# A change to a kernel

A Trainium2 kernel in raw Bass. Each change is traced through the code before it is run; then its result is given, and at the end why.

## The inputs

The reference program's inputs, by name, type and shape:

~~~text
x: float32 [3125, 256]
src: int32 [50000]
dst: int32 [50000]
edge_attr_18: float32 [50000, 18]
edge_type_16: int32 [50000]
L0_gnn_Wqkv: float32 [256, 512]
L0_gnn_bqkv: float32 [512]
L0_gnn_Wk_rpe: float32 [18, 128]
L0_gnn_bk_rpe: float32 [128]
L0_gnn_Wq_rpe: float32 [18, 128]
L0_gnn_bq_rpe: float32 [128]
L1_gnn_relvectors: float32 [16, 256]
L1_gnn_w_ih: float32 [768, 256]
L1_gnn_w_hh: float32 [768, 256]
L1_gnn_b_ih: float32 [768]
L1_gnn_b_hh: float32 [768]
~~~

## The kernel

This version passes the check below. Parts that the changes do not touch are left out, as marked.

~~~python
from contextlib import ExitStack, contextmanager
import concourse.bass as bass
import numpy as np
from concourse import mybir
ALU = mybir.AluOpType
ACT = mybir.ActivationFunctionType
AX_X = mybir.AxisListType.X
F32 = mybir.dt.float32
BF16 = mybir.dt.bfloat16
I32 = mybir.dt.int32
P = 128
N, E = 3125, 50000
DIM, H, D, RP, NREL = 256, 16, 8, 18, 16
DH = H * D
NT = -(-N // P)
NPAD = NT * P
LAST = N - (NT - 1) * P
EP, EC = 125, 400
G = 8
TWO = 2 * G
# ... lines 21 to 26 stand in the diff
REC = 24
C_ONE, C_SRC, C_DST, C_TYPE, C_RANK = 18, 19, 20, 21, 22
# ... lines 29 to 34 stand in the diff
@contextmanager
def chunks(engine, count, body):
    with engine.Fori(0, count // body) as n:
        yield engine.snap(n * body)
# ... lines 39 to 45 left out
def makers(nc, ctx, stage):
# ... lines 47 to 50 left out
    def sem(name):
        sems.append(nc.alloc_semaphore(f"{stage}_{name}"))
        return sems[-1]
    ctx.callback(give_back)
    return (lambda name, shape, dt: ctx.enter_context(nc.sbuf_tensor(f"{stage}_{name}", shape, dt)),
            lambda name, shape, dt: ctx.enter_context(nc.psum_tensor(f"{stage}_{name}", shape, dt)), sem)
class Shared:
    pass
def constants(nc, s, sb):
# ... lines 60 to 62 left out
    s.before = sb("before", [P, P], F32)
    s.after = sb("after", [P, P], F32)
    s.ident = sb("ident", [P, P], F32)
# ... lines 66 to 71 stand in the diff
        sb, pb, sem = makers(nc, ctx, "constants")
        attr = s.tab[0:EP, :, :, :].rearrange("p a b c -> p (a b c)")[:, 0:2 * EC * RP].bitcast(F32)
        ints = [sb(f"ints{k}", [EP, EC], I32) for k in range(3)]
        tmp = [sb(f"shifted{k}", [EP, EC], I32) for k in range(4)]
        keysT = [sb(f"keysT{k}", [100, E // 100], I32) for k in range(2)]
        hiTi = [sb(f"hiTi{k}", [100, E // 100], I32) for k in range(2)]
# ... lines 78 to 85 left out
        loads, loaded_attr, loadedT = sem("loads"), sem("loaded_attr"), sem("loadedT")
        iotas, filled, base_done, dve_done = sem("iotas"), sem("filled"), sem("base_done"), sem("dve_done")
        next_in, flag_step, most_turned = sem("next_in"), sem("flag_step"), sem("most_turned")
        pads, hi_out, attr_done = sem("pads"), sem("hi_out"), sem("attr_done")
        with nc.Block() as block:
# ... lines 91 to 124 left out
            def _(pe):
                pe.wait_ge(flag_step, 4)
                pe.transpose(ps_most[0:1, 0:EP], most[:, :], s.ident[0:EP, 0:EP]).then_inc(most_turned, 1)
            @block.vector
            def _(dve):
                dve.memset(following[:, EC - 1:EC], N).then_inc(flag_step, 1)
                dve.memset(pad[:, :], 0.0).then_inc(base_done, 1)
                dve.wait_ge(base_done, 1)
                dve.memset(pad[:, DIM + DH + C_SRC:DIM + DH + C_SRC + 1], -1.0).then_inc(base_done, 1)
                dve.memset(pad[:, DIM + DH + C_DST:DIM + DH + C_DST + 1], -1.0).then_inc(base_done, 1)
                dve.memset(s.ones[:, :], 1.0).then_inc(dve_done, 1)
# ... lines 136 to 141 stand in the diff
                dve.tensor_copy(s.pcol[:, :], pcol_i[:, :]).then_inc(dve_done, 1)
                dve.wait_ge(filled, 4)
                dve.tensor_copy(s.ident_b[:, :], s.ident[:, :]).then_inc(dve_done, 1)
# ... lines 145 to 151 stand in the diff
                for k in range(2):
                    dve.tensor_scalar(tmp[2 * k][:, :], ints[k][:, :], 7, None, ALU.arith_shift_right).then_inc(dve_done, 1)
                    dve.tensor_scalar(tmp[2 * k + 1][:, :], ints[k][:, :], 127, None, ALU.bitwise_and).then_inc(dve_done, 1)
                    dve.tensor_copy(s.key[k][:, :], ints[k][:, :]).then_inc(dve_done, 1)
                for k, c in enumerate((C_SRC, C_DST, C_TYPE)):
# ... lines 157 to 163 stand in the diff
                dve.tensor_reduce(most[:, :], drop[:, :], AX_X, ALU.max).then_inc(flag_step, 1)
                dve.wait_ge(most_turned, 1)
# ... lines 166 to 169 left out
                for k in range(2):
                    dve.tensor_copy(s.hi[k][:, :], tmp[2 * k][:, :]).then_inc(dve_done, 1)
                    dve.tensor_copy(s.lo[k][:, :], tmp[2 * k + 1][:, :]).then_inc(dve_done, 1)
def stage_schedule(nc, s, k):
    with ExitStack() as ctx:
        sb, pb, sem = makers(nc, ctx, f"schedule{k}")
# ... lines 176 to 184 left out
        step = sem("step")
# ... lines 186 to 188 left out
        pre, pt, pst = psum[0][0:NT, 0:2], psum[1][:, 0:J], psum[2][:, 0:J]
# ... lines 190 to 192 left out
            def _(pool):
                pool.iota(iotaj_i[:, :], pattern=[[1, J]], base=0, channel_multiplier=0).then_inc(iota_made, 1)
            @block.tensor
            def _(pe):
                pe.wait_ge(step, 6)
                pe.matmul(pre, s.after[0:NT, 0:NT], small[:, 0:2], start=True, stop=True).then_inc(sums, 1)
                pe.wait_ge(step, 15)
                pe.matmul(pt, wide[:, 0, :], gone[:, :], start=True, stop=True).then_inc(sums, 1)
                pe.matmul(pst, wide[:, 1, :], gone[:, :], start=True, stop=True).then_inc(sums, 1)
# ... lines 202 to 204 left out
                def link(ins):
                    n[0] += 1
                    ins.then_inc(step, 1)
                    dve.wait_ge(step, n[0])
# ... lines 209 to 233 left out
def stage_count_project(nc, s, io):
    K = EC // NT
    with ExitStack() as ctx:
        sb, pb, sem = makers(nc, ctx, "count")
        hist = [pb(f"hist{k}", [P, 512], F32) for k in range(2)]
        ps = pb("proj", [P, 512], F32)
        Lr = [sb(f"Lr{k}", [EP, K, P], BF16) for k in range(2)]
        Hr = [sb(f"Hr{k}", [EP, K, NT], BF16) for k in range(2)]
        zero = sb("zero", [EP, P], BF16)
        xT = s.scores_or_h[:, 0:2 * NPAD].rearrange("p (a n) -> p a n", a=2)
# ... lines 244 to 252 stand in the diff
        lo_made = [sem(f"lo_made{k}") for k in range(2)]
        hi_made = [sem(f"hi_made{k}") for k in range(2)]
        zeroed, ended, kept, loads = sem("zeroed"), sem("ended"), sem("kept"), sem("loads")
        made, scaled, copied, x_cut = sem("made"), sem("scaled"), sem("copied"), sem("x_cut")
        wa_in, wa_cut, wa_placed = sem("wa_in"), sem("wa_cut"), sem("wa_placed")
        top, mid, sub1, sub2 = sem("top"), sem("mid"), sem("sub1"), sem("sub2")
        with nc.Block() as block:
            @block.sync
            def _(sp):
                for a in range(2):
# ... lines 263 to 265 left out
                    sp.dma_start(W[:, a, DIM:DIM + DH], w[:, DH:2 * DH]).then_inc(loads, 16)
                    sp.dma_start(W[:, a, DIM + DH:], w[:, 0:DH]).then_inc(loads, 16)
                sp.dma_start(b[:, 0:DIM], io["bqkv"][:, 2 * DH:]).then_inc(loads, 16)
                sp.dma_start(b[:, DIM:DIM + DH], io["bqkv"][:, DH:2 * DH]).then_inc(loads, 16)
                sp.dma_start(b[:, DIM + DH:], io["bqkv"][:, 0:DH]).then_inc(loads, 16)
                sp.wait_ge(zeroed, 3)
                for a in range(6):
                    for c, name in enumerate("qk"):
# ... lines 274 to 283 stand in the diff
                dve.memset(xT[:, :, N:NPAD], 0.0).then_inc(zeroed, 1)
                dve.memset(Wa[:, :], 0.0).then_inc(zeroed, 1)
                dve.sem_inc(made, 1)
                dve.wait_ge(loads, 16 * 11)
                dve.wait_ge(zeroed, 2)
# ... lines 289 to 329 left out
            def _(act):
                act.sem_inc(copied, 1)
                act.sem_inc(scaled, 1)
                with act.Fori(0, NT) as t:
                    act.wait_ge(made, t + 2)
                    act.wait_ge(sub1, t + 1)
                    act.activation(full[:, 0:384], ps[:, 0:384], ACT.Copy).then_inc(copied, 1)
                    act.activation(full[:, 384:512], ps[:, 384:512], ACT.Copy, scale=SCALE).then_inc(scaled, 1)
                    act.wait_ge(copied, t + 2)
                    act.wait_ge(scaled, t + 2)
# ... lines 340 to 349 stand in the diff
                pool.sem_inc(sub2, 1)
                with pool.Fori(0, NT) as t:
                    pool.wait_ge(top, t + 1)
                    pool.wait_ge(sub2, t + 1)
                    pool.tensor_tensor(rest[:, None, :], full[:, None, :], s.tab[:, bass.ds(t, 1), 0, :], ALU.subtract).then_inc(sub1, 1)
                    pool.wait_ge(mid, t + 1)
# ... lines 356 to 364 stand in the diff
        sb, pb, sem = makers(nc, ctx, f"rank{k}")
        hist = pb("hist", [P, 512], F32)
        look = [pb(f"look{a}", [P, 512], F32) for a in range(4)]
        Lr = sb("Lr", [EP, TWO, P], BF16)
# ... lines 369 to 375 left out
        snap = sb("snap", [NT, G, P], F32)
# ... lines 377 to 380 left out
        off_made, hT_made, snapped, looked, ranked = sem("off_made"), sem("hT_made"), sem("snapped"), sem("looked"), sem("ranked")
# ... lines 382 to 384 left out
            def _(sp):
                with when(sp, flag):
                    with chunks(sp, EC, TWO) as i:
                        for half in range(2):
                            g = i + half * G
                            sp.wait_ge(compared, g + G)
                            sp.dma_start(keyb[:, half, :, :], keyT[None, bass.ds(g, G), :].to_broadcast([P, G, EP])).then_inc(key_in[half], 16)
                            sp.wait_ge(hT_made, g + G)
                            sp.dma_start(hib[:, half, :, :], s.hiT2[k][None, bass.ds(g, G), :].to_broadcast([32, G, EP])).then_inc(hi_in[half], 16)
# ... lines 394 to 450 left out
                            def prepare(q):
                                dve.tensor_scalar(Lr[:, half * G + q, :], s.iota_b[0:EP, :], s.lo[k][:, bass.ds(g + q, 1)], None,
                                                  ALU.is_equal).then_inc(lo_made, 1)
                                dve.wait_ge(looked, g + q + 1 + G)
                                dve.scalar_tensor_tensor(out=same[:, q, :], in0=keyb[0:EP, half, q, :],
                                                         scalar=s.key[k][:, bass.ds(g + q, 1)], in1=s.after[0:EP, 0:EP],
                                                         op0=ALU.is_equal, op1=ALU.mult).then_inc(compared, 1)
# ... lines 458 to 474 left out
        sb, pb, sem = makers(nc, ctx, "sort_records")
        out = [sb(f"rec_out{q}", [EP, REC], F32) for q in range(G)]
        at = sb("rec_at", [EP, G], I32)
# ... lines 478 to 481 left out
            def _(dve):
                with when(dve, flag):
                    with chunks(dve, EC, G) as i:
                        for q in range(G):
                            dve.wait_ge(scattered[q], i * 2 + 16)
                            dve.tensor_copy(out[q][:, :], s.rec[:, bass.ds(i + q, 1), :]).then_inc(copied, 1)
                            dve.tensor_copy(at[:, q:q + 1], s.place[:, bass.ds(i + q, 1)]).then_inc(idx_copied, 1)
# ... lines 489 to 505 left out
        sb, pb, sem = makers(nc, ctx, "store_records")
        stored = sem("stored")
        with nc.Block() as block:
            @block.sync
            def _(sp):
                with when(sp, flag):
                    sp.dma_start(s.recs[0:E, :].rearrange("(p c) k -> p (c k)", p=EP),
                                 s.rec[:, :, :].rearrange("p c k -> p (c k)")).then_inc(stored, 16)
                    sp.wait_ge(stored, 16)
def stage_rows(nc, s):
    with ExitStack() as ctx:
        sb, pb, sem = makers(nc, ctx, "rows")
# ... lines 518 to 521 left out
        idx = sb("idx", [P, 2, G], I32)
# ... lines 523 to 529 left out
        valid_made, idxf_made, idx_made, src_kept = sem("valid_made"), sem("idxf_made"), sem("idx_made"), sem("src_kept")
        type_kept = sem("type_kept")
        oh_made, turned, ohT_made, fetched, evicted = sem("oh_made"), sem("turned"), sem("ohT_made"), sem("fetched"), sem("evicted")
# ... lines 533 to 535 left out
            def _(sp):
                first = [sp.alloc_register(f"rows_first{q}") for q in range(G)]
                with chunks(sp, J, TWO) as i:
                    for half in range(2):
                        g = i + half * G
                        sp.load(first, s.start_of[1][0:1, bass.ds(g, G)])
                        sp.wait_ge(rec_free, g + G)
                        for q in range(G):
                            at = sp.snap(first[q], min_val=0, max_val=E)
                            sp.dma_start(rec[:, half, q, :], s.recs[bass.ds(at, P), :]).then_inc(rec_in[half], 16)
# ... lines 546 to 603 left out
                        def turned_copy(q):
                            act.wait_ge(turned, g + q + 1 + G)
                            act.activation(ohT[:, q, :], psT[q % 2][:, 0:P], ACT.Copy).then_inc(ohT_made, 1)
# ... lines 607 to 632 left out
def stage_scores(nc, s, io):
    AHEAD = 2
    with ExitStack() as ctx:
        sb, pb, sem = makers(nc, ctx, "scores")
        psT = [pb(f"psT{a}", [P, 2 * 512], BF16) for a in range(4)]
        psQ = [pb(f"psQ{a}", [P, 512], F32) for a in range(4)]
# ... lines 639 to 642 left out
        turnedT = sb("turnedT", [P, G, 2 * P], BF16)
# ... lines 644 to 648 left out
        oh_made, turned, copied, fetched, keyed = sem("oh_made"), sem("turned"), sem("copied"), sem("fetched"), sem("keyed")
        multiplied, summed, cleared = sem("multiplied"), sem("summed"), sem("cleared")
        with nc.Block() as block:
            @block.sync
            def _(sp):
                first = [sp.alloc_register(f"score_first{q}") for q in range(G)]
                with chunks(sp, J, FOUR) as i:
                    for group in range(4):
                        g, half = i + group * G, group % 2
                        sp.load(first, s.start_of[0][0:1, bass.ds(g, G)])
                        sp.wait_ge(keyed, g + G)
                        for q in range(G):
                            at = sp.snap(first[q], min_val=0, max_val=E)
                            sp.dma_start(km[:, group, q, :], s.rows[bass.ds(at, P), DIM:ROW]).then_inc(km_in[group], 16)
# ... lines 663 to 721 left out
            def _(pe):
# ... lines 723 to 733 left out
                with chunks(pe, J, FOUR) as i:
                    for group in range(4):
                        g, half = i + group * G, group % 2
                        pe.load(tile, s.tile_of[0][0:1, bass.ds(g, G)])
                        for q in range(G):
# ... lines 739 to 741 left out
                                turn(g + G, 1 - half, q + AHEAD - G)
# ... lines 743 to 749 stand in the diff
                                last = pe.matmul(psQ[q // 2][:, at:at + DH], turnedT[:, q, 0:P],
                                                 s.tab[:, bass.ds(t, 1), a, DIM + DH:], start=False, stop=(a == 2),
                                                 skip_group_check=True)
                            last.then_inc(fetched, 1)
            @block.scalar
            def _(act):
                act.sem_inc(copied, 4)
                with chunks(act, J, G) as g:
                    for q in range(G):
                        act.wait_ge(turned, g + q + 1 + TWO)
                        act.wait_ge(fetched, g + q + 1)
                        act.activation(turnedT[:, q, :], psT[q % 4][:, 0:2 * P], ACT.Copy).then_inc(copied, 1)
NG = J // G
def stage_softmax(nc, s):
    L = NG * P
    with ExitStack() as ctx:
        sb, pb, sem = makers(nc, ctx, "softmax")
# ... lines 767 to 785 left out
        step, handed, pe_step, masked, key_rows = sem("step"), sem("handed"), sem("pe_step"), sem("masked"), sem("key_rows")
# ... lines 787 to 795 left out
                def link(ins):
                    n[0] += 1
                    ins.then_inc(step, 1)
                    dve.wait_ge(step, n[0])
# ... lines 800 to 924 left out
        sb, pb, sem = makers(nc, ctx, "attend")
# ... lines 926 to 930 left out
        weighted, copied, oh_made, summed, added, zeroed = (sem("weighted"), sem("copied"), sem("oh_made"),
                                                            sem("summed"), sem("added"), sem("zeroed"))
# ... lines 933 to 958 left out
            def _(act):
                with chunks(act, J, FOUR) as i:
                    for group in range(4):
                        g, half = i + group * G, group % 2
                        act.wait_ge(summed, g + G)
                        act.activation(msg[:, half, :, DIM:UW], s.score[:, bass.ds(g, G), :], ACT.Copy).then_inc(copied, G)
# ... lines 965 to 1000 left out
def stage_norm(nc, s, io):
    with ExitStack() as ctx:
        sb, pb, sem = makers(nc, ctx, "norm")
# ... lines 1004 to 1006 left out
        stats = sb("stats", [P, NT, 6], F32)
        mv = sb("mv", [P, NT, 2], F32)
        std = sb("std", [P, NT], F32)
        rstd = sb("rstd", [P, NT], F32)
        x_in, step, normed, rooted, stored = sem("x_in"), sem("step"), sem("normed"), sem("rooted"), sem("stored")
        full = NT - 1
        with nc.Block() as block:
            @block.sync
            def _(sp):
                sp.wait_ge(step, 1)
                sp.dma_start(x[:, 0:full, :], io["x"][0:full * P, :].rearrange("(t p) f -> p t f", p=P)).then_inc(x_in, 16)
                sp.dma_start(x[0:LAST, full, :], io["x"][full * P:N, :]).then_inc(x_in, 16)
                sp.wait_ge(normed, NT)
                sp.dma_start(s.h_dram[0:full * P, :].rearrange("(t p) f -> p t f", p=P), s.h[:, 0:full, :]).then_inc(stored, 16)
                sp.dma_start(s.h_dram[full * P:N, :], s.h[0:LAST, full, :]).then_inc(stored, 16)
                sp.wait_ge(stored, 32)
            @block.scalar
            def _(act):
                act.wait_ge(step, 5)
                act.activation(std[:, :], mv[:, :, 1], ACT.Sqrt, bias=s.eps[:, 0:1]).then_inc(rooted, 1)
            @block.vector
            def _(dve):
                n = [0]
                def link(ins):
                    n[0] += 1
                    ins.then_inc(step, 1)
                    dve.wait_ge(step, n[0])
# ... lines 1034 to 1036 left out
                for t in range(NT):
                    ins = dve.tensor_tensor(s.h[:, t, :].rearrange("p (h d) -> p h d", h=H),
# ... lines 1039 to 1046 left out
                for t in range(NT):
                    dve.bn_stats(stats[:, t, :], s.h[:, t, :]).then_inc(s.sum_made, 1)
                dve.wait_ge(s.sum_made, 2 * NT)
                for t in range(NT):
                    ins = dve.bn_aggr(mv[:, t, :], stats[:, t, :])
                    if t == NT - 1:
                        link(ins)
                dve.wait_ge(rooted, 1)
                link(dve.reciprocal(rstd[:, :], std[:, :]))
# ... lines 1056 to 1072 stand in the diff
                    for group in range(4):
                        g, half = i + group * G, group % 2
                        pool.wait_ge(idx_made, g + G)
                        pool.sem_inc(s.pool_passed, 1)
                        for q in range(G):
                            pool.wait_ge(summed, g + q + 1)
                            pool.sem_inc(s.pool_passed, 1)
                            pool.indirect_dma_start(
                                out=nbr[half * G + q][:, 0:DIM], out_offset=None, in_=s.h_dram,
                                in_offset=bass.IndirectOffsetOnAxis(ap=idx[:, group, q:q + 1], axis=0)
                            ).then_inc(gathered[half * G + q], 16)
# ... lines 1084 to 1092 stand in the diff
                            pe.wait_ge(gathered[half * G + q], i + 16 + 16 * (group // 2))
                            pe.wait_ge(added, g + q + 1)
                            pe.matmul(ps[q % 4][:, 0:LW], oh[:, half, q, :], nbr[half * G + q][:, :], start=True,
# ... lines 1096 to 1106 stand in the diff
                dve.sem_inc(added, 4)
# ... lines 1108 to 1114 stand in the diff
                                      ALU.is_equal).then_inc(oh_made, 1)
                    dve.tensor_scalar(nbr[slot * G + q][:, DIM:LW], s.iota[:, 0:NREL],
# ... lines 1117 to 1119 left out
                with chunks(dve, J, TWO) as i:
                    for half in range(2):
                        g = i + half * G
                        dve.load(tile, s.tile_of[1][0:1, bass.ds(g, G)])
                        for q in range(G):
                            onehot(g + G, 1 - half, q)
                            t = dve.snap(tile[q], min_val=0, max_val=NT - 1)
                            dve.wait_ge(summed, g + q + 1 + TWO)
                            dve.wait_ge(added, g + q + 4)
# ... lines 1129 to 1134 stand in the diff
        psX = [pb(f"psX{a}", [P, 512], F32) for a in range(2)]
# ... lines 1136 to 1189 stand in the diff
                                  start=True, stop=False)
# ... lines 1191 to 1270 stand in the diff
    s.rows = dram("rows", (EPAD, ROW), F32)
    s.recs = dram("recs", (EPAD, REC), F32)
    s.h_dram = dram("h_rows", (N, DIM), F32)
    s.hiT = [dram(f"hiT{k}", (E,), F32) for k in range(2)]
    s.hiT2 = [a.rearrange("(c p) -> c p", p=EP) for a in s.hiT]
    with ExitStack() as ctx:
        sb = lambda n, sh, dt: ctx.enter_context(nc.sbuf_tensor(n, sh, dt))
        constants(nc, s, sb)
        s.sum_made = ctx.enter_context(nc.semaphore("sum_made"))
        s.pool_passed = ctx.enter_context(nc.semaphore("pool_passed"))
        s.sum_made2 = ctx.enter_context(nc.semaphore("sum_made2"))
# ... lines 1282 to 1301 stand in the diff
                    s.rec = sbe("rec", [EP, EC, REC], F32)
                    s.most_drop = sbe("most_drop", [1, 1], F32)
                    s.unsorted = sbe("unsorted", [1, 1], I32)
                    s.sorted = sbe("sorted", [1, 1], I32)
# ... lines 1306 to 1319 left out
                stage_scores(nc, s, io)
            stage_softmax(nc, s)
            s.acc = sbl("acc", [P, NT, UW], F32)
# ... lines 1323 to 1329 stand in the diff
    import concourse.bacc as bacc
# ... lines 1331 to 1347 left out
    io = {name: nc.dram_tensor(f"in_{name}", a.shape, mybir.dt.from_np(a.dtype), kind="ExternalInput").ap()
# ... lines 1349 to 1353 left out
~~~

## The check

Each version is built for the chip and then run in the instruction-level simulator with its race detector on. The run must end, and the outputs must be finite and agree with the reference within bounds. A version can fail by a data race, a semaphore race, a deadlock, NaN or inf, wrong values, a read of memory that it has not written, or a refusal by the build. The simulator fills memory that was never written with NaN and refuses most reads of bytes that still belong to an earlier tile.

## Change 1, to the kernel above

~~~diff
--- before.py
+++ after.py
@@ -21,6 +21,7 @@
 FOUR = 4 * G
 J = -(-((E + NT * (P - 1)) // P) // FOUR) * FOUR
 EPAD = E + P
+NH = 2 * (J // FOUR)
 SCALE = D ** -0.5
 BIG = 1e30
 SKIP = float(1 << 17)
@@ -29,6 +30,7 @@
 ROW = DIM + DH + REC
 KM = DH + REC
 RA = RP + 1
+PW = 2 * DH + 4 * DIM
 UW = DIM + H
 LW = DIM + NREL
 EPS_SOFTMAX, EPS_NORM = 1e-16, 1e-5
@@ -66,6 +68,7 @@
     s.ident_b = sb("ident_b", [P, P], BF16)
     s.ones = sb("ones", [P, P], F32)
     s.negp = sb("negp", [P, 1], F32)
+    s.ones_b = sb("ones_b", [6, P], BF16)
     s.eps = sb("eps", [P, 2], F32)
 def stage_constants(nc, s, io):
     with ExitStack() as ctx:
@@ -136,6 +139,7 @@
                 dve.memset(s.rec[:, :, C_ONE:C_ONE + 1], 1.0).then_inc(dve_done, 1)
                 dve.memset(s.rec[:, :, REC - 1:REC], 0.0).then_inc(dve_done, 1)
                 dve.memset(s.eps[:, 0:1], EPS_NORM).then_inc(dve_done, 1)
+                dve.memset(s.ones_b[:, :], 1.0).then_inc(dve_done, 1)
                 dve.wait_ge(iotas, 2)
                 dve.tensor_copy(s.iota[:, :], iota_i[:, :]).then_inc(dve_done, 1)
                 dve.tensor_copy(s.iota_b[:, :], iota_i[:, :]).then_inc(dve_done, 1)
@@ -145,7 +149,7 @@
                 dve.wait_ge(loadedT, 32)
                 for k in range(2):
                     dve.tensor_scalar(hiTi[k][:, :], keysT[k][:, :], 7, None, ALU.arith_shift_right).then_inc(dve_done, 1)
-                dve.wait_ge(dve_done, 10)
+                dve.wait_ge(dve_done, 11)
                 for k in range(2):
                     dve.tensor_copy(hiTf[k][:, :], hiTi[k][:, :]).then_inc(hi_out, 1)
                 dve.wait_ge(loads, 48)
@@ -157,7 +161,7 @@
                     dve.tensor_copy(s.rec[:, :, c], ints[k][:, :]).then_inc(dve_done, 1)
                 dve.wait_ge(next_in, 32)
                 dve.tensor_copy(drop[:, :], following[:, :]).then_inc(flag_step, 1)
-                dve.wait_ge(dve_done, 19)
+                dve.wait_ge(dve_done, 20)
                 dve.wait_ge(flag_step, 2)
                 dve.tensor_tensor(drop[:, :], s.key[1][:, :], drop[:, :], ALU.subtract).then_inc(flag_step, 1)
                 dve.wait_ge(flag_step, 3)
@@ -244,9 +248,9 @@
         W = sb("Wqkv", [P, 2, 512], F32)
         b = sb("bqkv", [1, 512], F32)
         xt = sb("x_tile", [P, 2, P], F32)
-        Wa = sb("Wa", [P, 2 * DH], F32)
-        Wa_rest = sb("Wa_rest", [P, 2 * DH], F32)
-        Wa_part = [sb(f"Wa_part{a}", [P, 2 * DH], BF16) for a in range(2)]
+        Wa = sb("Wa", [P, PW], F32)
+        Wa_rest = s.by_source[:, 0:PW]
+        Wa_part = [sb("Wa_mid", [P, PW], BF16)[:, :], Wa[:, 0:PW // 2].bitcast(BF16)]
         full = sb("full", [P, 512], F32)
         rest = sb("rest", [P, 512], F32)
         counted = [sem(f"counted{k}") for k in range(2)]
@@ -274,10 +278,20 @@
                         cols = slice(c * DH, (c + 1) * DH)
                         sp.dma_start(Wa[a * RA:a * RA + RP, cols], io[f"W{name}_rpe"]).then_inc(wa_in, 16)
                         sp.dma_start(Wa[a * RA + RP:(a + 1) * RA, cols], io[f"b{name}_rpe"]).then_inc(wa_in, 16)
+                for a in range(3):
+                    c = 2 * DH
+                    sp.dma_start(Wa[a:a + 1, c:c + 2 * DIM], io["b_ih"][:, 0:2 * DIM]).then_inc(wa_in, 16)
+                    sp.dma_start(Wa[a:a + 1, c + 3 * DIM:c + 4 * DIM], io["b_ih"][:, 2 * DIM:]).then_inc(wa_in, 16)
+                    sp.dma_start(Wa[3 + a:4 + a, c:c + 3 * DIM], io["b_hh"]).then_inc(wa_in, 16)
                 sp.wait_ge(wa_cut, 4)
-                sp.dma_start(s.W6[3 * RA:5 * RA, :], Wa_part[0][3 * RA:5 * RA, :]).then_inc(wa_placed, 16)
-                sp.dma_start(s.W6[5 * RA:6 * RA, :], Wa_part[1][5 * RA:6 * RA, :]).then_inc(wa_placed, 16)
-                sp.wait_ge(wa_placed, 32)
+                w = slice(0, 2 * DH)
+                sp.dma_start(s.parts[3 * RA:5 * RA, w], Wa_part[0][3 * RA:5 * RA, w]).then_inc(wa_placed, 16)
+                sp.dma_start(s.parts[5 * RA:6 * RA, w], Wa_part[1][5 * RA:6 * RA, w]).then_inc(wa_placed, 16)
+                for a in (0, 3):
+                    for c in range(2):
+                        r = slice(a + 1 + c, a + 2 + c)
+                        sp.dma_start(s.parts[r, 2 * DH:], Wa_part[c][r, 2 * DH:]).then_inc(wa_placed, 16)
+                sp.wait_ge(wa_placed, 96)
             @block.vector
             def _(dve):
                 dve.memset(zero[:, :], 0.0).then_inc(zeroed, 1)
@@ -340,10 +354,10 @@
                     act.activation(s.tab[:, bass.ds(t, 1), 0, :], full[:, None, :], ACT.Copy).then_inc(top, 1)
                     act.wait_ge(sub1, t + 2)
                     act.activation(s.tab[:, bass.ds(t, 1), 1, :], rest[:, None, :], ACT.Copy).then_inc(mid, 1)
-                act.wait_ge(wa_in, 16 * 24)
-                act.activation(s.W6[:, :], Wa[:, :], ACT.Copy).then_inc(wa_cut, 1)
+                act.wait_ge(wa_in, 16 * 33)
+                act.activation(s.parts[:, :], Wa[:, :], ACT.Copy).then_inc(wa_cut, 1)
                 act.wait_ge(wa_cut, 2)
-                act.activation(Wa_part[0][:, :], Wa_rest[:, :], ACT.Copy).then_inc(wa_cut, 1)
+                act.activation(Wa_part[0], Wa_rest, ACT.Copy).then_inc(wa_cut, 1)
             @block.gpsimd
             def _(pool):
                 pool.sem_inc(sub1, 1)
@@ -356,9 +370,9 @@
                     pool.tensor_tensor(s.tab[:, bass.ds(t, 1), 2, :], rest[:, None, :], s.tab[:, bass.ds(t, 1), 1, :],
                                        ALU.subtract).then_inc(sub2, 1)
                 pool.wait_ge(wa_cut, 1)
-                pool.tensor_tensor(Wa_rest[:, :], Wa[:, :], s.W6[:, :], ALU.subtract).then_inc(wa_cut, 1)
+                pool.tensor_tensor(Wa_rest, Wa[:, :], s.parts[:, :], ALU.subtract).then_inc(wa_cut, 1)
                 pool.wait_ge(wa_cut, 3)
-                pool.tensor_tensor(Wa_part[1][:, :], Wa_rest[:, :], Wa_part[0][:, :], ALU.subtract).then_inc(wa_cut, 1)
+                pool.tensor_tensor(Wa_part[1], Wa_rest, Wa_part[0], ALU.subtract).then_inc(wa_cut, 1)
 def stage_rank(nc, s, io, k, flag=None):
     keyT = io[("srcT", "dstT")[k]]
     with ExitStack() as ctx:
@@ -743,7 +757,7 @@
                             pe.wait_ge(copied, g + q + 1 + 4)
                             pe.wait_ge(multiplied, g + q // 2 * 2 + 2)
                             at = q % 2 * 2 * DH
-                            pe.matmul(psQ[q // 2][:, at:at + 2 * DH], turnedT[:, q, P:2 * P], s.W6[:, :], start=True,
+                            pe.matmul(psQ[q // 2][:, at:at + 2 * DH], turnedT[:, q, P:2 * P], s.parts[:, 0:2 * DH], start=True,
                                       stop=False, skip_group_check=True)
                             t = pe.snap(tile[q], min_val=0, max_val=NT - 1)
                             for a in range(3):
@@ -1056,17 +1070,28 @@
                 for t in range(NT):
                     dve.tensor_scalar(s.h[:, t, :], s.h[:, t, :], mv[:, t, 0:1], rstd[:, t:t + 1],
                                       ALU.subtract, ALU.mult).then_inc(normed, 1)
-def stage_neighbours(nc, s):
+def stage_neighbours(nc, s, io):
     with ExitStack() as ctx:
         sb, pb, sem = makers(nc, ctx, "neighbours")
         ps = [pb(f"nb_ps{a}", [P, 512], F32) for a in range(4)]
+        psX = pb("nb_psX", [P, 512], F32)
+        psG = [pb(f"nb_psG{a}", [P, 512], F32) for a in range(2)]
         nbr = [sb(f"nbr{q}", [P, LW], F32) for q in range(TWO)]
         idx = sb("nb_idx", [P, 4, G], I32)
         oh = sb("oh", [P, 2, G, P], F32)
+        wh = sb("wh", [P, 2, 3 * DIM], F32)
+        h_tile = sb("h_tile", [P, DIM], F32)
+        hT = sb("hT", [P, 2, P], F32)
         gathered = [sem(f"gathered{q}") for q in range(TWO)]
         idx_made, typed, oh_made, summed, added, zeroed = (sem("idx_made"), sem("typed"), sem("oh_made"),
                                                            sem("summed"), sem("added"), sem("zeroed"))
+        w_in, h_cut, h_turned, hT_made, gh_made, gh_kept = (sem(n) for n in (
+            "w_in", "h_cut", "h_turned", "hT_made", "gh_made", "gh_kept"))
         with nc.Block() as block:
+            @block.sync
+            def _(sp):
+                for a in range(2):
+                    sp.dma_start(wh[:, a, :], io["whhT"][a * P:(a + 1) * P, :]).then_inc(w_in, 16)
             @block.gpsimd
             def _(pool):
                 with chunks(pool, J, FOUR) as i:
@@ -1084,9 +1109,27 @@
             @block.tensor
             def _(pe):
                 pe.sem_inc(summed, TWO)
-                with chunks(pe, J, FOUR) as i:
+                pe.wait_ge(w_in, 32)
+                def turn_h(t):
+                    pe.wait_ge(h_cut, t + 1)
+                    pe.wait_ge(hT_made, t + 1)
+                    pe.transpose(psX[:, 0:P], h_tile[:, 0:P], s.ident[:, :])
+                    pe.transpose(psX[:, P:2 * P], h_tile[:, P:2 * P], s.ident[:, :]).then_inc(h_turned, 1)
+                def products_h(t):
+                    pe.wait_ge(hT_made, t + 2)
+                    pe.wait_ge(gh_kept, 2 * t + 2)
+                    for c, cols in enumerate((slice(0, 2 * DIM), slice(2 * DIM, 3 * DIM))):
+                        out = psG[c][:, 0:cols.stop - cols.start]
+                        pe.matmul(out, s.ones_b[:, :], s.parts[0:6, 2 * DH + cols.start:2 * DH + cols.stop], start=True,
+                                  stop=False)
+                        for a in range(2):
+                            last = pe.matmul(out, hT[:, a, :], wh[:, a, cols], start=False, stop=(a == 1))
+                        last.then_inc(gh_made, 1)
+                with pe.Fori(0, J // FOUR) as n:
+                    i = pe.snap(n * FOUR)
                     for group in range(4):
                         g, half = i + group * G, group % 2
+                        (turn_h, products_h)[half](2 * n + group // 2)
                         for q in range(G):
                             pe.wait_ge(typed, g + q + 1)
                             pe.wait_ge(oh_made, g + q + 1)
@@ -1096,11 +1139,30 @@
                                       stop=True).then_inc(summed, 1)
             @block.scalar
             def _(act):
-                with chunks(act, J, FOUR) as i:
+                def indices(g, slot):
+                    act.wait_ge(summed, g + 1)
+                    act.activation(idx[:, slot, :], s.src_of[:, bass.ds(g, G)], ACT.Copy).then_inc(idx_made, G)
+                act.sem_inc(hT_made, 1)
+                act.sem_inc(gh_kept, 2)
+                act.wait_ge(zeroed, 4)
+                for group in range(2):
+                    indices(group * G, group)
+                with act.Fori(0, J // FOUR) as n:
+                    i = act.snap(n * FOUR)
                     for group in range(4):
-                        g = i + group * G
-                        act.wait_ge(summed, g + 1)
-                        act.activation(idx[:, group, :], s.src_of[:, bass.ds(g, G)], ACT.Copy).then_inc(idx_made, G)
+                        g, t = i + group * G, 2 * n + group // 2
+                        indices(g + TWO, (group + 2) % 4)
+                        if group % 2 == 0:
+                            act.wait_ge(hT_made, t + 1)
+                            act.activation(h_tile[:, None, :], s.h[:, bass.ds(t, 1), :], ACT.Copy).then_inc(h_cut, 1)
+                            act.wait_ge(h_turned, t + 1)
+                            act.wait_ge(gh_kept, 2 * t + 2)
+                            act.activation(hT[:, :, :], psX[:, 0:2 * P].rearrange("p (a n) -> p a n", a=2),
+                                           ACT.Copy).then_inc(hT_made, 1)
+                        else:
+                            act.wait_ge(gh_made, 2 * t + 2)
+                            act.activation(s.gh[:, bass.ds(t, 1), 0:2 * DIM], psG[0][:, None, :], ACT.Copy).then_inc(gh_kept, 1)
+                            act.activation(s.gh[:, bass.ds(t, 1), 2 * DIM:], psG[1][:, None, 0:DIM], ACT.Copy).then_inc(gh_kept, 1)
             @block.vector
             def _(dve):
                 tile = [dve.alloc_register(f"nb_tile{q}") for q in range(G)]
@@ -1108,7 +1170,8 @@
                 dve.memset(s.acc2[:, :, :], 0.0).then_inc(zeroed, 1)
                 dve.memset(s.relD[:, J:J + G], -1.0).then_inc(zeroed, 1)
                 dve.memset(s.type_of[:, J:J + G], 0.0).then_inc(zeroed, 1)
-                dve.wait_ge(zeroed, 3)
+                dve.memset(s.src_of[:, J:J + TWO], 0).then_inc(zeroed, 1)
+                dve.wait_ge(zeroed, 4)
                 def onehot(n, slot, q):
                     dve.wait_ge(summed, n + q + 1)
                     dve.tensor_scalar(oh[:, slot, q, :], s.iota[:, :], s.relD[:, bass.ds(n + q, 1)], None,
@@ -1129,6 +1192,7 @@
                             dve.tensor_tensor(s.acc2[:, bass.ds(t, 1), :], s.acc2[:, bass.ds(t, 1), :],
                                               ps[q % 4][:, None, 0:LW], ALU.add).then_inc(added, 1)
 def stage_gru(nc, s, io, out):
+    BATCH = 5
     with ExitStack() as ctx:
         sb, pb, sem = makers(nc, ctx, "gru")
         psC = pb("psC", [P, 512], F32)
@@ -1136,54 +1200,49 @@
         psRZ = [pb(f"psRZ{a}", [P, 512], F32) for a in range(2)]
         psN = [pb(f"psN{a}", [P, 512], F32) for a in range(2)]
         wi = sb("wi", [P, 2, 3 * DIM], F32)
-        wh = sb("wh", [P, 2, 3 * DIM], F32)
-        bi = sb("bi", [1, 3 * DIM], F32)
-        bh = sb("bh", [1, 3 * DIM], F32)
         rel = sb("rel", [NREL, DIM], F32)
         cT = sb("cT", [NREL, 2, P], F32)
         redT = sb("redT", [P, 2, 2, P], F32)
-        hT = sb("hT", [P, 2, 2, P], F32)
-        rz = sb("rz", [P, 2, 512], F32)
+        pre = sb("pre", [P, 2, 2 * DIM], F32)
+        rz = sb("rz", [P, 3, 2 * DIM], F32)
+        rn = sb("rn", [P, 2, DIM], F32)
+        pre_n = sb("pre_n", [P, 2, DIM], F32)
         nn = sb("nn", [P, 2, DIM], F32)
         w1 = sb("w1", [P, 2, DIM], F32)
-        w2 = sb("w2", [P, 2, DIM], F32)
         stats = sb("stats", [P, 2, 6], F32)
-        mv = sb("mv", [P, 2, 2], F32)
-        std = sb("std", [P, 2], F32)
-        rstd = sb("rstd", [P, 2], F32)
-        y = sb("y", [P, 4, DIM], F32)
+        mv = sb("mv", [P, NT, 2], F32)
+        std = sb("std", [P, NT], F32)
+        rstd = sb("rstd", [P, NT], F32)
+        y = sb("y", [P, NT, DIM], F32)
         loads, c_turned, cT_made, turned, T_made = sem("loads"), sem("c_turned"), sem("cT_made"), sem("turned"), sem("T_made")
         gates, gates_n, sig, tanh_done, rooted = sem("gates"), sem("gates_n"), sem("sig"), sem("tanh_done"), sem("rooted")
-        step = sem("step")
-        stored = [sem(f"stored{a}") for a in range(4)]
-        S = 9
+        gates_added, reset, cand_added, diffed, mixed = (sem(n) for n in ("gates_added", "reset", "cand_added", "diffed", "mixed"))
+        blended, y_made, stats_made, mv_made, inverted, normed, stored = (sem(n) for n in (
+            "blended", "y_made", "stats_made", "mv_made", "inverted", "normed", "stored"))
         with nc.Block() as block:
             @block.sync
             def _(sp):
                 for a in range(2):
                     sp.dma_start(wi[:, a, :], io["wihT"][a * P:(a + 1) * P, :]).then_inc(loads, 16)
-                    sp.dma_start(wh[:, a, :], io["whhT"][a * P:(a + 1) * P, :]).then_inc(loads, 16)
-                sp.dma_start(bi[:, :], io["b_ih"]).then_inc(loads, 16)
-                sp.dma_start(bh[:, :], io["b_hh"]).then_inc(loads, 16)
                 sp.dma_start(rel[:, :], io["rel"]).then_inc(loads, 16)
-                for t in range(NT):
-                    rows = P if t < NT - 1 else LAST
-                    sp.wait_ge(step, S * (t + 1))
-                    sp.dma_start(out[t * P:t * P + rows, :], y[0:rows, t % 4, :]).then_inc(stored[t % 4], 16)
-                for a in range(4):
-                    sp.wait_ge(stored[a], 16 * len(range(a, NT, 4)))
+                full = NT - 1
+                for t in range(0, NT, BATCH):
+                    end = min(t + BATCH, full)
+                    sp.wait_ge(normed, min(t + BATCH, NT))
+                    sp.dma_start(out[t * P:end * P, :].rearrange("(t p) f -> p t f", p=P), y[:, t:end, :]).then_inc(stored, 16)
+                sp.dma_start(out[full * P:N, :], y[0:LAST, full, :]).then_inc(stored, 16)
+                sp.wait_ge(stored, 16 * (NT // BATCH + 1))
             @block.tensor
             def _(pe):
-                pe.wait_ge(loads, 16 * 7)
-                def prepare(t):
-                    b = t % 2
+                pe.wait_ge(loads, 16 * 3)
+                def turn_counts(t):
                     if t >= 1:
                         pe.wait_ge(cT_made, t)
                     pe.transpose(psC[0:NREL, 0:P], s.acc2[:, t, DIM:LW], s.ident[:, :]).then_inc(c_turned, 1)
+                def prepare(t):
+                    b = t % 2
                     if t >= 2:
-                        pe.wait_ge(T_made, 2 * (t - 1))
-                    for a in range(2):
-                        pe.transpose(psX[b][:, 256 + a * P:256 + (a + 1) * P], s.h[:, t, a * P:(a + 1) * P], s.ident[:, :])
+                        pe.wait_ge(T_made, t - 1)
                     pe.wait_ge(cT_made, t + 1)
                     for a in range(2):
                         pe.matmul(psX[b][:, a * P:(a + 1) * P], s.acc2[:, t, a * P:(a + 1) * P], s.ident[:, :],
@@ -1191,80 +1250,112 @@
                         last = pe.matmul(psX[b][:, a * P:(a + 1) * P], rel[:, a * P:(a + 1) * P], cT[:, b, :],
                                          start=False, stop=True)
                     last.then_inc(turned, 1)
+                turn_counts(0)
+                turn_counts(1)
                 prepare(0)
                 for t in range(NT):
                     b = t % 2
+                    if t + 2 < NT:
+                        turn_counts(t + 2)
                     if t + 1 < NT:
                         prepare(t + 1)
-                    pe.wait_ge(T_made, 2 * (t + 1))
+                    pe.wait_ge(T_made, t + 1)
                     if t >= 2:
-                        pe.wait_ge(sig, t - 1)
-                        pe.wait_ge(step, S * (t - 2) + 2)
-                    pe.matmul(psRZ[b][:, :], s.ones[0:1, :], bi[:, 0:512], start=True, stop=False)
-                    pe.matmul(psRZ[b][:, :], s.ones[0:1, :], bh[:, 0:512], start=False, stop=False)
+                        pe.wait_ge(gates_added, t - 1)
+                        pe.wait_ge(cand_added, t - 1)
                     for a in range(2):
-                        pe.matmul(psRZ[b][:, :], redT[:, b, a, :], wi[:, a, 0:512], start=False, stop=False)
+                        last = pe.matmul(psRZ[b][:, :], redT[:, b, a, :], wi[:, a, 0:2 * DIM], start=(a == 0), stop=(a == 1))
+                    last.then_inc(gates, 1)
+                    pe.matmul(psN[b][:, 0:DIM], s.ones_b[:, :], s.parts[0:6, 2 * DH + 3 * DIM:], start=True, stop=False)
                     for a in range(2):
-                        last = pe.matmul(psRZ[b][:, :], hT[:, b, a, :], wh[:, a, 0:512], start=False, stop=(a == 1))
-                    last.then_inc(gates, 1)
-                    pe.matmul(psN[b][:, 0:DIM], s.ones[0:1, :], bi[:, 512:], start=True, stop=False)
-                    for a in range(2):
-                        pe.matmul(psN[b][:, 0:DIM], redT[:, b, a, :], wi[:, a, 512:], start=False, stop=(a == 1))
-                    pe.matmul(psN[b][:, DIM:], s.ones[0:1, :], bh[:, 512:], start=True, stop=False)
-                    for a in range(2):
-                        last = pe.matmul(psN[b][:, DIM:], hT[:, b, a, :], wh[:, a, 512:], start=False, stop=(a == 1))
+                        last = pe.matmul(psN[b][:, 0:DIM], redT[:, b, a, :], wi[:, a, 2 * DIM:], start=False, stop=(a == 1))
                     last.then_inc(gates_n, 1)
             @block.scalar
             def _(act):
-                def copies(t):
+                def counts_copy(t):
+                    act.wait_ge(c_turned, t + 1)
+                    if t >= 2:
+                        act.wait_ge(turned, t - 1)
+                    act.activation(cT[:, t % 2, :], psC[0:NREL, 0:P], ACT.Copy).then_inc(cT_made, 1)
+                def turned_copy(t):
                     b = t % 2
-                    act.wait_ge(c_turned, t + 1)
-                    act.activation(cT[:, b, :], psC[0:NREL, 0:P], ACT.Copy).then_inc(cT_made, 1)
                     act.wait_ge(turned, t + 1)
                     if t >= 2:
                         act.wait_ge(gates_n, t - 1)
-                    act.activation(redT[:, b, :, :], psX[b][:, 0:256].rearrange("p (a n) -> p a n", a=2), ACT.Copy).then_inc(T_made, 1)
-                    act.activation(hT[:, b, :, :], psX[b][:, 256:512].rearrange("p (a n) -> p a n", a=2), ACT.Copy).then_inc(T_made, 1)
-                copies(0)
-                for t in range(NT):
-                    b = t % 2
+                    act.activation(redT[:, b, :, :], psX[b][:, 0:2 * P].rearrange("p (a n) -> p a n", a=2), ACT.Copy).then_inc(T_made, 1)
+                counts_copy(0)
+                counts_copy(1)
+                turned_copy(0)
+                for t in range(NT + 1):
+                    if t + 2 < NT:
+                        counts_copy(t + 2)
                     if t + 1 < NT:
-                        copies(t + 1)
-                    act.wait_ge(gates, t + 1)
-                    if t >= 2:
-                        act.wait_ge(step, S * (t - 2) + 5)
-                    act.activation(rz[:, b, :], psRZ[b][:, :], ACT.Sigmoid).then_inc(sig, 1)
-                    act.wait_ge(step, S * t + 2)
-                    act.activation(nn[:, b, :], w2[:, b, :], ACT.Tanh).then_inc(tanh_done, 1)
-                    act.wait_ge(step, S * t + 7)
-                    act.activation(std[:, b:b + 1], mv[:, b, 1:2], ACT.Sqrt, bias=s.eps[:, 0:1]).then_inc(rooted, 1)
+                        turned_copy(t + 1)
+                    if t < NT:
+                        act.wait_ge(gates_added, t + 1)
+                        if t >= 3:
+                            act.wait_ge(mixed, t - 2)
+                        act.activation(rz[:, t % 3, :], pre[:, t % 2, :], ACT.Sigmoid).then_inc(sig, 1)
+                    if t >= 1:
+                        act.wait_ge(cand_added, t)
+                        if t >= 3:
+                            act.wait_ge(blended, t - 2)
+                        act.activation(nn[:, (t - 1) % 2, :], pre_n[:, (t - 1) % 2, :], ACT.Tanh).then_inc(tanh_done, 1)
+                    if t >= 2 and (t - 1) % BATCH == 0:
+                        act.wait_ge(mv_made, t - 1)
+                        act.activation(std[:, t - 1 - BATCH:t - 1], mv[:, t - 1 - BATCH:t - 1, 1], ACT.Sqrt,
+                                       bias=s.eps[:, 0:1]).then_inc(rooted, 1)
+                act.wait_ge(mv_made, NT)
+                act.activation(std[:, NT - BATCH:NT], mv[:, NT - BATCH:NT, 1], ACT.Sqrt, bias=s.eps[:, 0:1]).then_inc(rooted, 1)
             @block.vector
             def _(dve):
-                n = [0]
-                def link(ins):
-                    n[0] += 1
-                    ins.then_inc(step, 1)
-                    dve.wait_ge(step, n[0])
-                for t in range(NT):
+                def gate_sums(t):
+                    b = t % 2
+                    dve.wait_ge(gates, t + 1)
+                    if t >= 2:
+                        dve.wait_ge(sig, t - 1)
+                    dve.tensor_tensor(pre[:, b, :], psRZ[b][:, :], s.gh[:, t, 0:2 * DIM], ALU.add).then_inc(gates_added, 1)
+                def candidate_sums(t):
                     b = t % 2
                     dve.wait_ge(sig, t + 1)
+                    dve.tensor_tensor(rn[:, b, :], rz[:, t % 3, 0:DIM], s.gh[:, t, 2 * DIM:], ALU.mult).then_inc(reset, 1)
                     dve.wait_ge(gates_n, t + 1)
-                    link(dve.tensor_tensor(w1[:, b, :], rz[:, b, 0:DIM], psN[b][:, DIM:], ALU.mult))
-                    link(dve.tensor_tensor(w2[:, b, :], w1[:, b, :], psN[b][:, 0:DIM], ALU.add))
+                    dve.wait_ge(reset, t + 1)
+                    if t >= 2:
+                        dve.wait_ge(tanh_done, t - 1)
+                    dve.tensor_tensor(pre_n[:, b, :], rn[:, b, :], psN[b][:, 0:DIM], ALU.add).then_inc(cand_added, 1)
+                def output(t):
+                    b = t % 2
                     dve.wait_ge(tanh_done, t + 1)
-                    link(dve.tensor_tensor(w1[:, b, :], s.h[:, t, :], nn[:, b, :], ALU.subtract))
-                    link(dve.tensor_tensor(w2[:, b, :], rz[:, b, DIM:], w1[:, b, :], ALU.mult))
-                    link(dve.tensor_tensor(w1[:, b, :], w2[:, b, :], nn[:, b, :], ALU.add))
-                    dve.tensor_tensor(w2[:, b, :], w1[:, b, :], s.h[:, t, :], ALU.add).then_inc(s.sum_made2, 1)
-                    dve.wait_ge(s.sum_made2, t + 1)
-                    link(dve.bn_stats(stats[:, b, :], w2[:, b, :]))
-                    link(dve.bn_aggr(mv[:, b, :], stats[:, b, :]))
-                    dve.wait_ge(rooted, t + 1)
-                    link(dve.reciprocal(rstd[:, b:b + 1], std[:, b:b + 1]))
-                    if t >= 4:
-                        dve.wait_ge(stored[t % 4], 16 * (t // 4))
-                    link(dve.tensor_scalar(y[:, t % 4, :], w2[:, b, :], mv[:, b, 0:1], rstd[:, b:b + 1],
-                                           ALU.subtract, ALU.mult))
+                    dve.tensor_tensor(w1[:, b, :], s.h[:, t, :], nn[:, b, :], ALU.subtract).then_inc(diffed, 1)
+                    dve.wait_ge(diffed, t + 1)
+                    dve.tensor_tensor(y[:, t, :], rz[:, t % 3, DIM:], w1[:, b, :], ALU.mult).then_inc(mixed, 1)
+                    dve.wait_ge(mixed, t + 1)
+                    dve.tensor_tensor(w1[:, b, :], y[:, t, :], nn[:, b, :], ALU.add).then_inc(blended, 1)
+                    dve.wait_ge(blended, t + 1)
+                    dve.tensor_tensor(y[:, t, :], w1[:, b, :], s.h[:, t, :], ALU.add).then_inc(y_made, 1)
+                    dve.wait_ge(y_made, t + 1)
+                    dve.bn_stats(stats[:, b, :], y[:, t, :]).then_inc(stats_made, 1)
+                    dve.wait_ge(stats_made, t + 1)
+                    dve.bn_aggr(mv[:, t, :], stats[:, b, :]).then_inc(mv_made, 1)
+                def normalise(k):
+                    tiles = range(k * BATCH, (k + 1) * BATCH)
+                    dve.wait_ge(rooted, k + 1)
+                    dve.reciprocal(rstd[:, tiles[0]:tiles[-1] + 1], std[:, tiles[0]:tiles[-1] + 1]).then_inc(inverted, 1)
+                    dve.wait_ge(inverted, k + 1)
+                    for t in tiles:
+                        dve.tensor_scalar(y[:, t, :], y[:, t, :], mv[:, t, 0:1], rstd[:, t:t + 1],
+                                          ALU.subtract, ALU.mult).then_inc(normed, 1)
+                for t in range(NT + 2):
+                    if t < NT:
+                        gate_sums(t)
+                    if 1 <= t <= NT:
+                        candidate_sums(t - 1)
+                    if t >= 2:
+                        output(t - 2)
+                    if t >= 3 and (t - 2) % BATCH == 0 and t - 2 < NT:
+                        normalise((t - 2) // BATCH - 1)
+                normalise(NT // BATCH - 1)
 def build(nc, io, out, upto=99):
     s = Shared()
     dram = lambda n, sh, dt: nc.dram_tensor(n, sh, dt, kind="Internal").ap()
@@ -1282,20 +1373,21 @@
         s.tile_of = [sb(f"tile_of{k}", [1, J], I32) for k in range(2)]
         s.start_of = [sb(f"start_of{k}", [1, J], I32) for k in range(2)]
         s.base = [sb(f"base{k}", [P, J], F32) for k in range(2)]
+        s.parts = sb("parts", [P, PW], BF16)
         s.relD = sb("relD", [P, J + G], F32)
-        s.src_of = sb("src_of", [P, J], I32)
+        s.src_of = sb("src_of", [P, J + TWO], I32)
         s.type_of = sb("type_of", [P, J + G], F32)
         s.scores_or_h = sb("scores_or_h", [P, J * H], F32)
         s.score = s.scores_or_h[:, :].rearrange("p (j h) -> p j h", h=H)
-        s.h = s.scores_or_h[:, 0:NT * DIM].rearrange("p (t d) -> p t d", d=DIM)
+        s.h = s.scores_or_h[:, 0:NH * DIM].rearrange("p (t d) -> p t d", d=DIM)
         with ExitStack() as layer0:
             sbl = lambda n, sh, dt: layer0.enter_context(nc.sbuf_tensor(n, sh, dt))
-            s.relS = sbl("relS", [P, J + G], F32)
-            s.validS = sbl("validS", [P, J], F32)
-            s.src_key = sbl("src_key", [P, J], F32)
+            s.by_source = sbl("by_source", [P, max(PW, 3 * J + G)], F32)
+            s.validS = s.by_source[:, 0:J]
+            s.src_key = s.by_source[:, J:2 * J]
+            s.relS = s.by_source[:, 2 * J:3 * J + G]
             with ExitStack() as tables:
                 s.tab = tables.enter_context(nc.sbuf_tensor("tab", [P, NT, 3, 512], BF16))
-                s.W6 = tables.enter_context(nc.sbuf_tensor("W6", [P, 2 * DH], BF16))
                 with ExitStack() as early:
                     sbe = lambda n, sh, dt: early.enter_context(nc.sbuf_tensor(n, sh, dt))
                     s.start = [sbe(f"start{k}", [NT, P], F32) for k in range(2)]
@@ -1323,7 +1415,8 @@
             stage_attend(nc, s)
             stage_norm(nc, s, io)
         s.acc2 = sb("acc2", [P, NT, LW], F32)
-        stage_neighbours(nc, s)
+        s.gh = sb("gh", [P, NH, 3 * DIM], F32)
+        stage_neighbours(nc, s, io)
         stage_gru(nc, s, io, out)
 def kernel(x, src, dst, edge_attr_18, edge_type_16, L0_gnn_Wqkv, L0_gnn_bqkv, L0_gnn_Wk_rpe, L0_gnn_bk_rpe,
            L0_gnn_Wq_rpe, L0_gnn_bq_rpe, L1_gnn_relvectors, L1_gnn_w_ih, L1_gnn_w_hh, L1_gnn_b_ih, L1_gnn_b_hh):
~~~

### Trace

1. The diff, in order.
 - Constants: `NH`, `PW`; new `s.ones_b` [6,P] BF16 with its memset; waits on `dve_done` go 10→11 and 19→20.
 - Count stage: `Wa` widens to `PW`; `Wa_rest` moves to `s.by_source`; `Wa_part[1]` moves onto `Wa`; nine DMAs on `wa_in`; six on `wa_placed`; `s.W6` becomes `s.parts`.
 - Scores: the matmul reads `s.parts[:, 0:2 * DH]`.
 - Neighbours: three more PSUM tensors, `wh`, `h_tile`, `hT`, six semaphores, h transposes and products on PE, prefetched indices on ScalarE, a pad in `src_of`.
 - GRU: rewritten as a pipeline, with `s.gh` in place of h products.
 - Build: `parts`, `src_of` J+16, `by_source`, `s.h` with NH tiles, `s.gh`.

2. Sizes. N=3125 gives NT=25. (50000+25*127)/128 rounds up to 416, a multiple of 32, so J=416, with 13 trips of FOUR=32. NH=26 and PW=256+1024=1280. `s.h` needs 26*256=6656 columns, and `scores_or_h` has 416*16=6656, so tile 25 lies within bounds. `by_source` has max(1280, 1256)=1280 columns.

3. Constants. Does the count of `dve_done` hold? ones 1, two rec memsets 3, eps 4, ones_b 5, iota 6, iota_b 7, pcol 8, ident_b 9, two shifts 11: this matches `dve.wait_ge(dve_done, 11)`. Six more for tmp and key make 17, three rec columns 20: this matches the second wait. Waits by other engines in the omitted lines cannot be checked.

4. Count stage. `wa_in` had 6*2*2=24 DMAs; `for a in range(3)` adds 9, so 33 as in `16 * 33`. All follow `sp.wait_ge(zeroed, 3)`, and the third increment is the `Wa` memset, so every byte is written. Rows 0-2 take b_ih and rows 3-5 take b_hh. The r,z columns hold both, columns 768:1024 only b_hh's n part, and 1024:1280 only b_ih's n part. The rest is zero.
 Does the alias of `Wa_part[1]` on `Wa` destroy a live operand? ScalarE reads `Wa` before `wa_cut` 1, and Pool reads it before `wa_cut` 2. The overwrite follows `pool.wait_ge(wa_cut, 3)`, whose third increment follows ScalarE's wait for 2. The alias is ordered. The placements wait for `wa_cut` 4: rows 1 and 4 get the middle part, rows 2 and 5 the low part, and 2+4 DMAs make 96. The `by_source` views feed later stages, and the writers of them that are printed nowhere cannot be checked.

5. Space in the GRU stage, in bytes per partition with small tensors rounded to 32. Constants about 3424 (omitted lines taken as iota, iota_b, pcol); tile_of and start_of 6656; base 3328; parts 2560; relD 1696; src_of 1728; type_of 1696; scores_or_h 26624; acc2 27200; gh 26*768*4=79872: 154784. The stage: wi 6144, rel 1024, cT 1024, redT 2048, pre 4096, rz 6144, rn, pre_n, nn and w1 8192, small ones 544, y 25600: 54816. The total is 209600, against about 208 KiB, the usable size that the Trainium skill's SBUF page gives. It fits with about 3,200 to spare. The count stage's total cannot be formed, as allocations of the early scope are left out.

6. Neighbours, PSUM and indices. Four `ps`, one `psX` and two `psG` make seven banks of eight. `indices(g + TWO, ...)` ends at g=408+16=424, reading columns 424:432 of 432, with the pad written by the fourth memset and `act.wait_ge(zeroed, 4)` before the reads.
 Can an index slot be overwritten while a gather reads it? Slot (group+2)%4 was last used by the group at g-16. The wait is for `summed` ≥ g+17, which means tile g is multiplied, hence all gathers of g-16 to g-9 have landed. The slots are safe.

7. Neighbours, first trip. What value of `summed` stands for which tile? `pe.sem_inc(summed, TWO)` sets 16. Each neighbour matmul ends with `.then_inc(summed, 1)`, so 17 means that tile 0 is multiplied. VectorE's `dve.wait_ge(summed, g + q + 1 + TWO)` before it reads `ps` agrees: 17 for tile 0.
 ScalarE before the loop: `indices(0, 0)` waits for 1 and `indices(8, 1)` waits for 9, both met by 16. In the loop, n=0, group=0, g=0, t=0, the first statement after the assignment is `indices(g + TWO, (group + 2) % 4)`. Inside, the parameter is 16, so `act.wait_ge(summed, g + 1)` waits for 17. Only after it come `act.wait_ge(hT_made, t + 1)` and the activation into `h_tile` with `.then_inc(h_cut, 1)`.
 PE: after `pe.wait_ge(w_in, 32)`, at group 0 it runs `(turn_h, products_h)[half](2 * n + group // 2)` with half=0, thus `turn_h(0)`, before the loop over q. Its first line is `pe.wait_ge(h_cut, t + 1)`, that is `h_cut` ≥ 1.

8. Is there a way out of that pair of waits? ScalarE needs `summed` 17, whose only printed source is the matmul of tile 0. That matmul stands behind `turn_h(0)` on PE. PE needs `h_cut` 1, whose only source is the ScalarE activation behind the wait for 17. The initial credit of `hT_made` (1) and of `gh_kept` (2) concerns other semaphores; `h_cut` gets no credit. PE is in order at a wait, so tile 0's matmul cannot pass it, and the Trainium skill's TensorE page has MATMULs keep program order, with only weight loads pulled ahead.
 Pool can gather sixteen tiles from the two prefetched groups, and VectorE can make the first one-hots; neither increments `summed` or `h_cut` in a printed line. The two engines therefore wait for each other on the first trip, on any schedule.

9. GRU, briefly. `gate_sums(t)` waits for `sig` t-1, and ScalarE's sigmoid waits for `gates_added` t+1 and, from t=3, `mixed` t-2. VectorE reaches `output(t-3)` at its trip t-1, before `gate_sums(t)`, so `mixed` t-2 is available. The square roots wait for `mv_made` 5 at t=6, and `output(4)` runs in VectorE's trip 6, after `gate_sums(6)` and `candidate_sums(5)`, whose needs ScalarE has issued by then. `normalise(0)` is at trip 7, after that root is requested. The output DMAs number 5 plus 1, matching `16 * (NT // BATCH + 1)`. No cycle shows here.

10. Weighing. The constants, the bias parts and the GRU counts close; the only uncertainty before the finding is the total of the early allocations. The certain fault is the cycle in the neighbours stage: ScalarE holds `h_cut` behind `summed` 17 while PE holds the 17th increment behind `h_cut` 1. The forecast is a hang or a reported deadlock, with layer 0 complete and the first neighbour tile never multiplied.

Verdict before the run: it deadlocks (chance of passing: 3 in 100).

### Result

The version deadlocked.

~~~text
DeadlockException: Deadlock detected!
simulate(): machine quiescent with 5 timeline(s) still parked — deadlock:
  Core 0: PE waits for ACT, ACT waits for PE.
  The program has branches, so an instruction said to be still to come may never run.
  Core 0: PE is stuck at I-8869 (EventSemaphore, just before kernel.py:1116): neighbours_h_cut (Sem126) is 0 and must be >= 1. ACT I-9169 (Activation, kernel.py:1157) would add 1, but comes 4 instructions after I-11515, where ACT is stuck; 1 more instruction would add to it.
  Core 0: ACT is stuck at I-11515 (FusedRegOps, just before kernel.py:1144): neighbours_summed (Sem122) is 16 and must be >= 17. PE I-8882 (Matmult, kernel.py:1138) would add 1, but comes 7 instructions after I-8869, where PE is stuck; 31 more instructions would add to it.
  Core 0: PL is stuck at I-8740 (EventSemaphore, just after kernel.py:1105): neighbours_idx_made (Sem119) is 16 and must be >= 24. ACT I-9157 (Activation, kernel.py:1144) would add 8, but comes 1 instruction after I-11515, where ACT is stuck; 3 more instructions would add to it.
  Core 0: DVE is stuck at I-9319 (RegisterAlu, just before kernel.py:1192): neighbours_summed (Sem122) is 16 and must be >= 17. PE I-8882 (Matmult, kernel.py:1138) would add 1, but comes 7 instructions after I-8869, where PE is stuck; 31 more instructions would add to it.
  ... the rest is left out
~~~

## Trying a fix

Step 7 found this fault and step 8 its closure. PE's `neighbours_h_cut` at 0, needing 1, and ACT's `neighbours_summed` at 16, needing 17, are the two waits; PL at 16 of 24 and DVE at 16 of 17 only follow. A repair can cut the tile before waiting for a product. The message's end is cut.

~~~diff
--- before.py
+++ after.py
@@ -1152,5 +1152,4 @@
                     for group in range(4):
                         g, t = i + group * G, 2 * n + group // 2
-                        indices(g + TWO, (group + 2) % 4)
                         if group % 2 == 0:
                             act.wait_ge(hT_made, t + 1)
@@ -1164,4 +1163,5 @@
                             act.activation(s.gh[:, bass.ds(t, 1), 0:2 * DIM], psG[0][:, None, :], ACT.Copy).then_inc(gh_kept, 1)
                             act.activation(s.gh[:, bass.ds(t, 1), 2 * DIM:], psG[1][:, None, 0:DIM], ACT.Copy).then_inc(gh_kept, 1)
+                        indices(g + TWO, (group + 2) % 4)
             @block.vector
             def _(dve):
~~~

ScalarE now serves `turn_h` or `products_h` before waiting for that group's first tile, the order PE follows. Pool still gets its indices two groups ahead, and the slot guard and all counts stay. In group 1, `summed` 25 needs only tile 8, before PE's next `turn_h`. Space is unchanged. The main risk is the GRU stage, which has not run; its printed waits close on recount, though left-out lines leave some doubt. Chance of passing: 87 in 100.

The patched version passed the check.

The run confirms that ScalarE's new order cures the cycle and that the GRU stage then completes; nothing was run on a chip. The prefetch, its slots and its wait values remain. It gives up issuing a group's index copy ahead of that group's h work. The kept `summed` wait is stricter than slot reuse needs, but Pool waits for the same count before that group's first gather. Both hunks form one move.

## Why change 1 failed

The rule comes from the code: two in-order engines hang when each one's increment stands behind its wait for the other's. Before the change there was no helper: the wait took its `g` from the group being processed, so the initial credit of 16 covered groups 0 and 1. The later groups waited for products that PE could reach, since it had no `turn_h` to wait in. A chip would hang too, since each wait precedes its own engine's increment; not run.

The trace in hindsight. Steps 7 and 8 decided it, and they hold. Step 10's "the only uncertainty" overlooks what steps 3 and 4 had left open. The totals recount: 154784 + 54816 = 209600 bytes, 9+2+6+3 = 20 for `dve_done`, 33 for `wa_in`, 96 for `wa_placed`.

Steps 3, 4 and 5 leave open other engines' waits, the `by_source` writers and the early allocations, all in left-out lines. The patched version differs from the failing one only in the place of ScalarE's `indices(g + TWO, (group + 2) % 4)`, so its pass settles those doubts for the check, along with the GRU order of step 9. The trace named no second fault.

To carry over. When a helper that contains a wait is called with an index moved ahead for prefetching, recompute the wait's value, on the first trip with the initial credit and on the later trips, and check that the increment which meets it does not stand behind a wait for something later on the caller's queue.
